# A change to a kernel

A Trainium2 kernel in Tile for eight cores. Each change is traced through the code before it is run; then its result is given, and at the end why.

## The inputs

From the reference program:

~~~python
kernel_name = 'mk_conv_preact_d1_conv_nchw768_a461b6'
_drawn_inputs = setup_float32
def setup_float32(seed: int = 0):
    np.random.seed(seed)
    _w = jnp.asarray
    def _rec_inputs():
        import jax
        import jax.numpy as jnp
        _gk = jax.random.key(0)
        x = -0.0001538 + 1 * jax.random.normal(jax.random.fold_in(_gk, 1), (8, 768, 32, 32), jnp.float32)
        return x
    x = _rec_inputs()
    def _L0_conv_setup():
        import jax, jax.numpy as jnp
        import numpy as np
        HEADS = 12
        key = jax.random.key(0)
        ks = jax.random.split(key, 5)
        B, C, H, W = (8, 768, 32, 32)
        s = 1.0 / np.sqrt(C)
        x = jax.random.normal(ks[0], (B, C, H, W), dtype=jnp.float32)
        Wq = jax.random.normal(ks[1], (C, C), dtype=jnp.float32) * s
        Wk = jax.random.normal(ks[2], (C, C), dtype=jnp.float32) * s
        Wv = jax.random.normal(ks[3], (C, C), dtype=jnp.float32) * s
        Wp = jax.random.normal(ks[4], (C, C), dtype=jnp.float32) * s
        return {'x': x, 'Wq': Wq, 'Wk': Wk, 'Wv': Wv, 'Wp': Wp}
    _L0_conv_all = _L0_conv_setup()
    _L0_conv_in = {k: v for k, v in _L0_conv_all.items() if k in ('Wq', 'Wk', 'Wv', 'Wp', )}
    del _L0_conv_all
    return {
        "x": x,
        "L0_conv_Wq": _L0_conv_in["Wq"],
        "L0_conv_Wk": _L0_conv_in["Wk"],
        "L0_conv_Wv": _L0_conv_in["Wv"],
        "L0_conv_Wp": _L0_conv_in["Wp"],
    }
def setup_float32(seed=0):
    import zlib
    import numpy as np
    out = dict(_drawn_inputs(seed))
    spreads = {}
    factors = {}
    for name, (base, spread) in spreads.items():
        noise = np.random.default_rng([zlib.crc32(name.encode()), seed]).standard_normal(out[name].shape)
        drawn = base * np.exp(spread * noise) if base else spread * noise
        out[name] = jnp.asarray(drawn.astype(out[name].dtype))
    for name, factor in factors.items():
        out[name] = (out[name] * factor).astype(out[name].dtype)
    return out
def setup_inputs():
    return {k: jnp.asarray(v).astype(jnp.bfloat16) for k, v in setup_float32(0).items()}
~~~

## The kernel

This version passes the check below.

~~~python
import ml_dtypes
import numpy as np
import concourse.bass as bass
import concourse.tile as tile
from concourse import mybir
from concourse.kernels.custom_comms.operand import get_peer_info
from concourse.libnrt import PhysicalAddress
from concourse.replica_groups import logical_to_physical_core_id
BF = mybir.dt.bfloat16
F32 = mybir.dt.float32
AF = mybir.ActivationFunctionType
ALU = mybir.AluOpType
ENG = mybir.EngineType
CHUNKS = [(0, 768), (768, 256)]
JP = 1
def input_shard_spec():
    return {"x": (("core_a", "core_b", "hbm"), None, None, None)}
def kernel(tc, ins, outs):
    nc = tc.nc
    xd = ins["x"].rearrange("o (p j) h w -> p (o j) (h w)", j=6)
    outd = outs[0].rearrange("b (p j) h w -> p b j (h w)", j=6)
    wd = {k: ins["L0_conv_W" + k] for k in "qkvp"}
    ident_d = nc.inline_tensor(np.eye(128).astype(ml_dtypes.bfloat16), name="ident_c")
    grp = np.kron(np.eye(32), np.full((4, 4), 1.0 / 24)).astype(np.float32)
    grp_d = nc.inline_tensor(grp, name="grp_c")
    from contextlib import ExitStack
    es = ExitStack()
    pers = es.enter_context(tc.sbuf_pool(name="pers", bufs=1))
    psS = es.enter_context(tc.psum_pool(name="psS", bufs=2))
    psV = es.enter_context(tc.psum_pool(name="psV", bufs=1))
    psM = es.enter_context(tc.psum_pool(name="psM", bufs=2))
    ptp = es.enter_context(tc.sbuf_pool(name="ptp", bufs=6))
    atp = es.enter_context(tc.sbuf_pool(name="atp", bufs=3))
    early = ExitStack()
    ep = early.enter_context(tc.sbuf_pool(name="early", bufs=1))
    x = pers.tile([128, 6, 1024], BF, name="x")
    ident = pers.tile([128, 128], BF, name="ident")
    G = pers.tile([128, 128], F32, name="G")
    kT = pers.tile([128, 6, 1024], BF, name="kT")
    qT = pers.tile([128, 6, 1024], BF, name="qT")
    V = pers.tile([128, 8, 12, 65], BF, name="V")
    aT = pers.tile([128, 6, 1024], BF, name="aT")
    WpT = pers.tile([128, 6, 768], BF, name="WpT")
    xn = ep.tile([128, 6, 1024], BF, name="xn")
    WT = {k: ep.tile([128, 6, 768], BF, name="WT" + k) for k in "qkv"}
    Wn = {k: ep.tile([128, 24, 192], BF, name="Wn" + k) for k in "kqvp"}
    def load_w(k, c0, c1, eng):
        for P in range(4):
            if k == "p":
                src = wd[k].rearrange("(C k) (ci P i) -> P k C ci i", k=32, P=4, i=32)[P]
                for ci in range(6):
                    eng.dma_start(out=Wn[k][32 * P : 32 * P + 32, c0:c1, 32 * ci : 32 * ci + 32], in_=src[:, c0:c1, ci, :])
            else:
                src = wd[k].rearrange("(C k) (P e) -> P k C e", k=32, P=4)[P]
                eng.dma_start(out=Wn[k][32 * P : 32 * P + 32, c0:c1, :], in_=src[:, c0:c1, :])
    Wf = {k: ep.tile([128, 768], BF, name="Wf" + k) for k in "kq"}
    nc.sync.dma_start(out=ident[:], in_=ident_d[:, :])
    for j in range(6):
        nc.sync.dma_start(out=x[:, j, :], in_=xd[:, j, :])
    for k in "kq":
        nc.sync.dma_start(out=Wf[k][:], in_=wd[k][0:128, :])
    nc.sync.dma_start(out=G[:], in_=grp_d[:, :])
    load_w("v", 0, 12, nc.sync)
    load_w("k", 4, 24, nc.sync)
    load_w("q", 4, 24, nc.sync)
    load_w("v", 12, 24, nc.sync)
    load_w("p", 0, 24, nc.sync)
    nc.gpsimd.memset(V[:, :, :, 64:65], 1.0)
    epst = pers.tile([128, 1], F32, name="epst")
    nc.gpsimd.memset(epst[:], 1e-5)
    warm = pers.tile([128, 1], F32, name="warm")
    nc.scalar.activation(warm[:], epst[:], AF.Sqrt)
    def wt_unit(k, t):
        def go():
            if k == "p":
                src = Wn[k][:, 4 * t : 4 * t + 4, :].rearrange("p C (j i) -> p j C i", j=6)
                dst = WpT
            else:
                src = Wn[k][:, 4 * t : 4 * t + 4, :].rearrange("p C (i j) -> p j C i", j=6)
                dst = WT[k]
            for j in range(6):
                nc.vector.transpose(dst[:, j, 128 * t : 128 * t + 128], src[:, j])
        return go
    DT, AT = (0, 2, 4, 5), (1, 3)
    st = pers.tile([128, 8, 6], F32, name="st")
    sa = pers.tile([128, 4], F32, name="sa")
    junk = ep.tile([128, 1024], BF, name="junk")
    for i, j in enumerate(DT):
        for h in range(2):
            nc.vector.bn_stats(st[:, 2 * i + h, :], x[:, j, 512 * h : 512 * h + 512])
    for i, j in enumerate(AT):
        nc.scalar.activation(junk[:], x[:, j, :], AF.Copy, accum_out=sa[:, i : i + 1])
        nc.scalar.activation(junk[:], x[:, j, :], AF.Square, accum_out=sa[:, 2 + i : 3 + i])
    for k in "kq":
        pm = psM.tile([128, 6, 128], BF, name="mt")
        for j in range(6):
            nc.tensor.transpose(pm[:, j, :], Wf[k][:, j:768:6], ident[:])
        nc.scalar.activation(WT[k][:, :, 0:128], pm[:], AF.Copy)
    sb = pers.tile([128, 2], F32, name="sb")
    nc.vector.tensor_reduce(sb[:], sa[:].rearrange("p (s i) -> p s i", i=2), axis=mybir.AxisListType.X, op=ALU.add)
    nc.vector.tensor_scalar(sb[:], sb[:], 1.0 / 1024, None, op0=ALU.mult)
    mv = pers.tile([128, 2], F32, name="mv")
    nc.vector.bn_aggr(mv[:], st[:])
    m2 = pers.tile([128, 2], F32, name="m2")
    nc.vector.scalar_tensor_tensor(mv[:, 1:2], mv[:, 0:1], mv[:, 0:1], mv[:, 1:2], op0=ALU.mult, op1=ALU.add)
    nc.vector.scalar_tensor_tensor(m2[:], mv[:], 4.0, sb[:], op0=ALU.mult, op1=ALU.add)
    gps = psV.tile([128, 2], F32, name="pv0")
    nc.tensor.matmul(gps[:], G[:], m2[:], start=True, stop=True)
    gs = pers.tile([128, 2], F32, name="gs")
    nc.vector.tensor_copy(gs[:], gps[:])
    nvar = pers.tile([128, 1], F32, name="nvar")
    nc.vector.scalar_tensor_tensor(nvar[:], gs[:, 0:1], gs[:, 0:1], gs[:, 1:2], op0=ALU.mult, op1=ALU.subtract)
    sd = pers.tile([128, 1], F32, name="sd")
    nc.scalar.activation(sd[:], nvar[:], AF.Sqrt, bias=epst[:], scale=-1.0)
    rstd = pers.tile([128, 1], F32, name="rstd")
    nc.vector.reciprocal(rstd[:], sd[:])
    nmr = pers.tile([128, 1], F32, name="nmr")
    nc.vector.scalar_tensor_tensor(nmr[:], gs[:, 0:1], -1.0, rstd[:], op0=ALU.mult, op1=ALU.mult)
    for j in range(6):
        if j in (2, 5):
            nc.scalar.activation(xn[:, j, :], x[:, j, :], AF.Identity, bias=nmr[:], scale=rstd[:])
        else:
            nc.vector.tensor_scalar(xn[:, j, :], x[:, j, :], gs[:, 0:1], rstd[:], op0=ALU.subtract, op1=ALU.mult)
    nc.scalar.activation(warm[:], epst[:], AF.Exp)
    def qk_unit(k, dst, pair, n0, w):
        def go():
            pm = psM.tile([128, w], F32, name="mt")
            for j in range(6):
                nc.tensor.matmul(pm[:], WT[k][:, j, pair * 128 : pair * 128 + 128], xn[:, j, n0 : n0 + w], start=j == 0, stop=j == 5)
            nc.vector.tensor_copy(dst[:, pair, n0 : n0 + w], pm[:])
        return go
    def v_unit(half, mt):
        def go():
            pm = psM.tile([128, 6, 64], F32, name="mt")
            for j in range(6):
                nc.tensor.matmul(pm[:], xn[:, j, mt * 128 : mt * 128 + 128], WT["v"][:, j, half * 384 : half * 384 + 384], start=j == 0, stop=j == 5)
            nc.vector.tensor_copy(V[:, mt, half * 6 : half * 6 + 6, 0:64], pm[:])
        return go
    macros = []
    for c, (n0, w) in enumerate(CHUNKS):
        nbs = w // 128
        for pair in range(6):
            blocks = [(mt, nb) for mt in range(8) for nb in range(nbs)]
            slots = [blocks[i : i + 4] for i in range(0, len(blocks), 4)]
            for i in range(0, len(slots), 2):
                macros.append((c, pair, slots[i : i + 2], i == 0, i + 2 >= len(slots)))
    first = {}
    last = {}
    fmt = {}
    for i, (c, pair, sl, _, _) in enumerate(macros):
        for q in sl:
            for mt, nb in q:
                fmt.setdefault((c, pair, mt), i)
    for i, (c, pair, _, _, _) in enumerate(macros):
        first.setdefault((c, pair), i)
        last[(c, pair)] = i
    fillers = []
    def add(dl, ea, cost, fn):
        fillers.append((dl, len(fillers), ea, cost, fn))
    for t in range(3):
        add(0.05, 0, 0, wt_unit("v", t))
    for t in range(3, 6):
        add(first[(0, 3)] - 3, 0, 0, wt_unit("v", t))
    for t in range(1, 6):
        add(first[(0, t)] - 2, 0, 0, wt_unit("k", t))
        add(first[(0, t)] - 2, 0, 0, wt_unit("q", t))
    for mt in range(8):
        add(fmt[(0, 0, mt)] + 1, 0, 1180, v_unit(0, mt))
    for mt in range(8):
        add(fmt[(0, 3, mt)] + 1, 0, 1180, v_unit(1, mt))
    for pair in range(6):
        f = first[(0, pair)]
        if pair:
            add(f, 0, 1580, qk_unit("k", kT, pair, 0, 512))
            add(f, 0, 1580, qk_unit("q", qT, pair, 0, 512))
            add(f, 0, 1580, qk_unit("q", qT, pair, 512, 512))
        add(fmt[(0, pair, 4)], 0, 1580, qk_unit("k", kT, pair, 512, 512))
    fillers = fillers
    late = []
    attn = {}
    def tr_unit(c, pair):
        n0, w = CHUNKS[c]
        nbs = w // 128
        def go():
            pm = psM.tile([128, w], BF, name="mt")
            for nb in range(nbs):
                nc.tensor.transpose(pm[:, nb * 128 : nb * 128 + 128], attn[(c, pair)][:, nb, :], ident[:])
            nc.vector.tensor_copy(aT[:, pair, n0 : n0 + w], pm[:])
        return go
    for c, (n0, w) in enumerate(CHUNKS):
        for pair in range(6):
            e = last[(c, pair)] + 2
            add(e + 0.5, e, 66 * w / 128, tr_unit(c, pair))
    for t in range(6):
        add(first[(1, 0)] - 14 + 2 * t, 12, 0, wt_unit("p", t))
    state = {}
    def S_mms(k):
        c, pair, slots, _, _ = macros[k]
        n0, w = CHUNKS[c]
        for si, sl in enumerate(slots):
            sp = psS.tile([128, 2, 512], F32, name="S")
            runs = []
            for i, (mt, nb) in enumerate(sl):
                if runs and runs[-1][0] == mt:
                    runs[-1][3] += 1
                else:
                    runs.append([mt, nb, i, 1])
            for mt, nb, i, cnt in runs:
                for h in range(2):
                    r = slice(64 * h, 64 * h + 64)
                    nc.tensor.matmul(
                        sp[:, h, i * 128 : (i + cnt) * 128],
                        kT[r, pair, mt * 128 : mt * 128 + 128],
                        qT[r, pair, n0 + nb * 128 : n0 + (nb + cnt) * 128],
                        start=True, stop=True,
                    )
            pt = ptp.tile([128, 2, 512], BF, name="PT")
            nc.scalar.activation(pt[:], sp[:], AF.Exp, scale=0.125)
            state[(k, si)] = pt
    pvt = {}
    def PV_mms(k):
        c, pair, slots, isf, isl = macros[k]
        n0, w = CHUNKS[c]
        nbs = w // 128
        if isf:
            pvt[0] = psV.tile([128, nbs, 65], F32, name="pv0")
            pvt[1] = psV.tile([128, nbs, 65], F32, name="pv1")
        for si, sl in enumerate(slots):
            pt = state.pop((k, si))
            for i, (mt, nb) in enumerate(sl):
                for h in range(2):
                    nc.tensor.matmul(
                        pvt[h][:, nb, :],
                        pt[:, h, i * 128 : i * 128 + 128],
                        V[:, mt, 2 * pair + h, :],
                        start=(mt == 0 and nb == 0), stop=(mt == 7 and nb == nbs - 1),
                        skip_group_check=True,
                    )
        if isl:
            at = atp.tile([128, nbs, 128], BF, name="attn")
            for h in range(2):
                rc = atp.tile([128, nbs, 1], F32, name="rc%d" % h)
                nc.vector.reciprocal(rc[:], pvt[h][:, :, 64:65])
                nc.vector.tensor_tensor(at[:, :, 64 * h : 64 * h + 64], pvt[h][:, :, 0:64], rc[:].to_broadcast([128, nbs, 64]), op=ALU.mult)
            attn[(c, pair)] = at
    def run_fillers(k, force=False):
        pass
    opened = {}
    def proj_unit(c, j, n0, w, ot, jj, off):
        def go():
            pm = psM.tile([128, w], F32, name="mt")
            for ci in range(6):
                nc.tensor.matmul(pm[:], WpT[:, ci, j : 768 : 6], aT[:, ci, n0 : n0 + w], start=ci == 0, stop=ci == 5)
            nc.vector.tensor_tensor(ot[:, jj, off : off + w], pm[:], x[:, j, n0 : n0 + w], op=ALU.add)
        return go
    ms = tc.manual_schedule(engines={ENG.PE, ENG.Activation})
    ms.__enter__()
    pk = psM.tile([128, 512], F32, name="mt")
    pq = psM.tile([128, 512], F32, name="mt")
    for j in (0, 1, 2, 3, 4, 5):
        nc.tensor.matmul(pk[:], WT["k"][:, j, 0:128], xn[:, j, 0:512], start=j == 0, stop=j == 5)
        nc.tensor.matmul(pq[:], WT["q"][:, j, 0:128], xn[:, j, 0:512], start=j == 0, stop=j == 5)
    nc.vector.tensor_copy(kT[:, 0, 0:512], pk[:])
    nc.scalar.activation(qT[:, 0, 0:512], pq[:], AF.Copy)
    qk_unit("q", qT, 0, 512, 512)()
    NM = len(macros)
    order = sorted(fillers)
    total = sum(f[3] for f in order)
    nph1 = first[(1, 0)]
    done_cost = 0.0
    def pump(k, lim, budget):
        used = 0.0
        while order:
            f = None
            for g in order:
                if g[2] <= k:
                    f = g
                    break
            if f is None:
                break
            if f[0] > lim and used >= budget:
                break
            order.remove(f)
            f[4]()
            used += f[3]
        return used
    ph1_cost = sum(f[3] for f in order if f[0] < nph1 + 1)
    for k in range(nph1):
        if k > 0:
            pass
        S_mms(k)
        if k > 0:
            PV_mms(k - 1)
        rem = sum(f[3] for f in order if f[0] < nph1)
        pump(k, k + 1, rem / (nph1 - k))
    pump(nph1, nph1, 0)
    early.close()
    lp = es.enter_context(tc.sbuf_pool(name="late", bufs=1))
    otp = es.enter_context(tc.sbuf_pool(name="otp", bufs=1))
    pieces = []
    for c, (n0, w) in enumerate(CHUNKS):
        for j0 in range(0, 6, JP):
            rv = lp.tile([128, 7, JP * w], BF, name="rv_%d_%d" % (c, j0))
            ot = otp.tile([128, JP, w], BF, name="ot_%d_%d" % (c, j0))
            pieces.append((c, j0, rv, ot))
    def add_proj(c):
        n0, w = CHUNKS[c]
        e = last[(c, 5)] + 2
        for c2, j0, rv, ot in pieces:
            if c2 != c:
                continue
            for jj in range(JP):
                for o in range(0, w, 512):
                    ww = min(512, w - o)
                    order.append((NM + 1, 10000 + len(order), e, 6 * ww * 0.513, proj_unit(c, j0 + jj, n0 + o, ww, ot, jj, o)))
    add_proj(0)
    order.sort()
    for k in range(nph1, NM):
        S_mms(k)
        PV_mms(k - 1)
        rem = sum(f[3] for f in order if f[2] < NM)
        pump(k, k + 1, rem / (NM - k))
    PV_mms(NM - 1)
    pump(NM + 10, NM + 10, 0)
    add_proj(1)
    pump(NM + 10, NM + 10, 0)
    ms.__exit__(None, None, None)
    with tc.collective(replica_groups=[list(range(8))], shared_outs=[p[2][:] for p in pieces], sems=len(pieces)) as cc:
        for arm in tc.SwitchCoreId([ENG.Pool, ENG.SP], n=128):
            r = arm.logical % 8
            base = arm.logical - r
            pas = [PhysicalAddress.from_phys(logical_to_physical_core_id(base + i, arm.node_id_4), node_id=arm.node_id_4) for i in range(8)]
            if r == 0:
                cc.wait_entry_barrier(synchronizes=[p[2][:] for p in pieces])
                infos = [get_peer_info(pas[i], pas[0]) for i in range(1, 8)]
                tot = sum(bin(i.peer_dma_mask).count("1") for i in infos)
                for i, (c, j0, rv, ot) in enumerate(pieces):
                    n0, w = CHUNKS[c]
                    for jj in range(JP):
                        nc.sync.dma_start(out=outd[:, 0, j0 + jj, n0 : n0 + w], in_=ot[:, jj, :])
                    cc.wait_inc(cc.sems[i], tot, acquire=[rv[:]])
                    for jj in range(JP):
                        nc.sync.dma_start(out=outd[:, 1:8, j0 + jj, n0 : n0 + w], in_=rv[:, :, jj * w : (jj + 1) * w])
            else:
                pi = get_peer_info(pas[r], pas[0])
                for i, (c, j0, rv, ot) in enumerate(pieces):
                    cc.remote_dma(rv[:, r - 1, :], ot[:].rearrange("p j n -> p (j n)"), remote_sem=cc.sems[i], pid=pi.peer_pid, routing_id=pi.peer_routing_id, dma_engine_mask=pi.peer_dma_mask)
    es.close()
~~~

## The check

Each version is built for the chip and then run in the instruction-level simulator with its race detector on. The run must end, and the outputs must be finite and agree with the reference within bounds. A version can fail by a data race, a semaphore race, a deadlock, NaN or inf, wrong values, a read of memory that it has not written, or a refusal by the build. The simulator fills memory that was never written with NaN and refuses most reads of bytes that still belong to an earlier tile. Tile gives a tile its slot at its first write; tiles of one tag take their slots in the order in which the code first writes them, while other ready work may be reordered; a deadlock over slots is found when the kernel is built. The race detector takes semaphore waits and drains, with what follows from them, as order. Queue order serves between TensorE's matmuls and transposes, except in the row-tile case below; on another engine it does not order a compute instruction's write after an earlier compute instruction's read, whatever the distance. It also counts as data races, when nothing orders them, two engines on one PSUM bank and 32-partition quadrant, reads included; two matmuls from different row tiles of one tiling mode into one bank and quadrant; and two Pool instructions in which different Q7 cores both read or both write the same 16 partitions, the cores being counted from each operand's start partition. A wait on an engine's compute instruction covers its earlier compute instructions. Most reads of SBUF or PSUM bytes last written under another tensor's name are refused, padding included.

## Change 1, to the kernel above

~~~diff
--- before.py
+++ after.py
@@ -1,18 +1,21 @@
+from contextlib import ExitStack
 import ml_dtypes
 import numpy as np
 import concourse.bass as bass
 import concourse.tile as tile
-from concourse import mybir
+from concourse import bass_isa, mybir
 from concourse.kernels.custom_comms.operand import get_peer_info
 from concourse.libnrt import PhysicalAddress
 from concourse.replica_groups import logical_to_physical_core_id
 BF = mybir.dt.bfloat16
 F32 = mybir.dt.float32
+I32 = mybir.dt.int32
 AF = mybir.ActivationFunctionType
 ALU = mybir.AluOpType
+AX = mybir.AxisListType
 ENG = mybir.EngineType
-CHUNKS = [(0, 768), (768, 256)]
-JP = 1
+CHUNKS = [(0, 512), (512, 256), (768, 256)]
+SAFE = 1120.0
 def input_shard_spec():
     return {"x": (("core_a", "core_b", "hbm"), None, None, None)}
 def kernel(tc, ins, outs):
@@ -23,14 +26,15 @@
     ident_d = nc.inline_tensor(np.eye(128).astype(ml_dtypes.bfloat16), name="ident_c")
     grp = np.kron(np.eye(32), np.full((4, 4), 1.0 / 24)).astype(np.float32)
     grp_d = nc.inline_tensor(grp, name="grp_c")
-    from contextlib import ExitStack
     es = ExitStack()
     pers = es.enter_context(tc.sbuf_pool(name="pers", bufs=1))
     psS = es.enter_context(tc.psum_pool(name="psS", bufs=2))
     psV = es.enter_context(tc.psum_pool(name="psV", bufs=1))
     psM = es.enter_context(tc.psum_pool(name="psM", bufs=2))
     ptp = es.enter_context(tc.sbuf_pool(name="ptp", bufs=6))
-    atp = es.enter_context(tc.sbuf_pool(name="atp", bufs=3))
+    atp = es.enter_context(tc.sbuf_pool(name="atp", bufs=7))
+    smp = es.enter_context(tc.sbuf_pool(name="smp", bufs=2))
+    xsp = es.enter_context(tc.sbuf_pool(name="xsp", bufs=1))
     early = ExitStack()
     ep = early.enter_context(tc.sbuf_pool(name="early", bufs=1))
     x = pers.tile([128, 6, 1024], BF, name="x")
@@ -41,35 +45,49 @@
     V = pers.tile([128, 8, 12, 65], BF, name="V")
     aT = pers.tile([128, 6, 1024], BF, name="aT")
     WpT = pers.tile([128, 6, 768], BF, name="WpT")
-    xn = ep.tile([128, 6, 1024], BF, name="xn")
-    WT = {k: ep.tile([128, 6, 768], BF, name="WT" + k) for k in "qkv"}
+    xn = pers.tile([128, 6, 1024], BF, name="xn")
+    WT = {"q": pers.tile([128, 6, 768], BF, name="WTq")}
+    for k in "kv":
+        WT[k] = ep.tile([128, 6, 768], BF, name="WT" + k)
     Wn = {k: ep.tile([128, 24, 192], BF, name="Wn" + k) for k in "kqvp"}
-    def load_w(k, c0, c1, eng):
+    ok = pers.tile([128, 3, 6], F32, name="ok")
+    okc = pers.tile([128, 3], F32, name="okc")
+    flag = {c: pers.tile([128, 1], I32, name="flag%d" % c) for c in (0, 1)}
+    kn = pers.tile([128, 6], F32, name="kn")
+    def load_w(k, c0, c1):
         for P in range(4):
             if k == "p":
                 src = wd[k].rearrange("(C k) (ci P i) -> P k C ci i", k=32, P=4, i=32)[P]
                 for ci in range(6):
-                    eng.dma_start(out=Wn[k][32 * P : 32 * P + 32, c0:c1, 32 * ci : 32 * ci + 32], in_=src[:, c0:c1, ci, :])
+                    nc.sync.dma_start(out=Wn[k][32 * P : 32 * P + 32, c0:c1, 32 * ci : 32 * ci + 32], in_=src[:, c0:c1, ci, :])
             else:
                 src = wd[k].rearrange("(C k) (P e) -> P k C e", k=32, P=4)[P]
-                eng.dma_start(out=Wn[k][32 * P : 32 * P + 32, c0:c1, :], in_=src[:, c0:c1, :])
-    Wf = {k: ep.tile([128, 768], BF, name="Wf" + k) for k in "kq"}
+                nc.sync.dma_start(out=Wn[k][32 * P : 32 * P + 32, c0:c1, :], in_=src[:, c0:c1, :])
+    PEW = [("k", 0), ("q", 0), ("v", 0), ("v", 1), ("v", 2)]
+    Wf = {u: ep.tile([128, 768], BF, name="Wf%s%d" % u) for u in PEW}
     nc.sync.dma_start(out=ident[:], in_=ident_d[:, :])
     for j in range(6):
         nc.sync.dma_start(out=x[:, j, :], in_=xd[:, j, :])
-    for k in "kq":
-        nc.sync.dma_start(out=Wf[k][:], in_=wd[k][0:128, :])
+    for k, t in PEW[:2]:
+        nc.sync.dma_start(out=Wf[(k, t)][:], in_=wd[k][128 * t : 128 * t + 128, :])
     nc.sync.dma_start(out=G[:], in_=grp_d[:, :])
-    load_w("v", 0, 12, nc.sync)
-    load_w("k", 4, 24, nc.sync)
-    load_w("q", 4, 24, nc.sync)
-    load_w("v", 12, 24, nc.sync)
-    load_w("p", 0, 24, nc.sync)
-    nc.gpsimd.memset(V[:, :, :, 64:65], 1.0)
+    for k, t in PEW[2:]:
+        nc.sync.dma_start(out=Wf[(k, t)][:], in_=wd[k][128 * t : 128 * t + 128, :])
+    load_w("k", 4, 24)
+    load_w("q", 4, 24)
+    load_w("v", 12, 24)
+    load_w("p", 0, 24)
     epst = pers.tile([128, 1], F32, name="epst")
     nc.gpsimd.memset(epst[:], 1e-5)
     warm = pers.tile([128, 1], F32, name="warm")
     nc.scalar.activation(warm[:], epst[:], AF.Sqrt)
+    sel = {"k": pers.tile([128, 2], BF, name="selk"), "q": pers.tile([128, 2], BF, name="selq")}
+    for k, val in (("k", 1.0), ("q", 64.0)):
+        nc.gpsimd.memset(sel[k][:], 0.0)
+        for h in range(2):
+            nc.gpsimd.memset(sel[k][64 * h : 64 * h + 64, h : h + 1], val)
+    nc.gpsimd.memset(V[:, :, :, 64:65], 1.0)
+    nc.gpsimd.memset(aT[:], 0.0)
     def wt_unit(k, t):
         def go():
             if k == "p":
@@ -81,6 +99,8 @@
             for j in range(6):
                 nc.vector.transpose(dst[:, j, 128 * t : 128 * t + 128], src[:, j])
         return go
+    ms = tc.manual_schedule(engines={ENG.PE, ENG.Activation})
+    ms.__enter__()
     DT, AT = (0, 2, 4, 5), (1, 3)
     st = pers.tile([128, 8, 6], F32, name="st")
     sa = pers.tile([128, 4], F32, name="sa")
@@ -91,13 +111,24 @@
     for i, j in enumerate(AT):
         nc.scalar.activation(junk[:], x[:, j, :], AF.Copy, accum_out=sa[:, i : i + 1])
         nc.scalar.activation(junk[:], x[:, j, :], AF.Square, accum_out=sa[:, 2 + i : 3 + i])
-    for k in "kq":
-        pm = psM.tile([128, 6, 128], BF, name="mt")
+    wu = psV.tile([128, 512], F32, name="pv1")
+    def warm_pe(n):
+        for _ in range(n):
+            nc.tensor.matmul(wu[:], ident[:], x[:, 0, 0:512], start=True, stop=True)
+    def pe_wt(u, pool, name):
+        k, t = u
+        pm = pool.tile([128, 6, 128], BF, name=name)
         for j in range(6):
-            nc.tensor.transpose(pm[:, j, :], Wf[k][:, j:768:6], ident[:])
-        nc.scalar.activation(WT[k][:, :, 0:128], pm[:], AF.Copy)
+            nc.tensor.transpose(pm[:, j, :], Wf[u][:, j:768:6], ident[:])
+        return WT[k][:, :, 128 * t : 128 * t + 128], pm[:]
+    warm_pe(10)
+    for u in PEW[:2]:
+        d, s = pe_wt(u, psM, "mt")
+        nc.scalar.activation(d, s, AF.Copy)
+    vw = [pe_wt(PEW[2], psS, "S"), pe_wt(PEW[3], psS, "S")]
+    nc.scalar.activation(*vw[0], AF.Copy)
     sb = pers.tile([128, 2], F32, name="sb")
-    nc.vector.tensor_reduce(sb[:], sa[:].rearrange("p (s i) -> p s i", i=2), axis=mybir.AxisListType.X, op=ALU.add)
+    nc.vector.tensor_reduce(sb[:], sa[:].rearrange("p (s i) -> p s i", i=2), axis=AX.X, op=ALU.add)
     nc.vector.tensor_scalar(sb[:], sb[:], 1.0 / 1024, None, op0=ALU.mult)
     mv = pers.tile([128, 2], F32, name="mv")
     nc.vector.bn_aggr(mv[:], st[:])
@@ -106,6 +137,7 @@
     nc.vector.scalar_tensor_tensor(m2[:], mv[:], 4.0, sb[:], op0=ALU.mult, op1=ALU.add)
     gps = psV.tile([128, 2], F32, name="pv0")
     nc.tensor.matmul(gps[:], G[:], m2[:], start=True, stop=True)
+    warm_pe(4)
     gs = pers.tile([128, 2], F32, name="gs")
     nc.vector.tensor_copy(gs[:], gps[:])
     nvar = pers.tile([128, 1], F32, name="nvar")
@@ -116,18 +148,27 @@
     nc.vector.reciprocal(rstd[:], sd[:])
     nmr = pers.tile([128, 1], F32, name="nmr")
     nc.vector.scalar_tensor_tensor(nmr[:], gs[:, 0:1], -1.0, rstd[:], op0=ALU.mult, op1=ALU.mult)
-    for j in range(6):
-        if j in (2, 5):
-            nc.scalar.activation(xn[:, j, :], x[:, j, :], AF.Identity, bias=nmr[:], scale=rstd[:])
-        else:
-            nc.vector.tensor_scalar(xn[:, j, :], x[:, j, :], gs[:, 0:1], rstd[:], op0=ALU.subtract, op1=ALU.mult)
+    XO = (0, 1, 2, 3, 4, 5)
+    for h in range(2):
+        cs = slice(512 * h, 512 * h + 512)
+        for j in XO:
+            if j in (2, 5):
+                nc.scalar.activation(xn[:, j, cs], x[:, j, cs], AF.Identity, bias=nmr[:], scale=rstd[:])
+            else:
+                nc.vector.tensor_scalar(xn[:, j, cs], x[:, j, cs], gs[:, 0:1], rstd[:], op0=ALU.subtract, op1=ALU.mult)
+    nc.scalar.activation(*vw[1], AF.Copy)
     nc.scalar.activation(warm[:], epst[:], AF.Exp)
-    def qk_unit(k, dst, pair, n0, w):
+    def evac_k(pair, n0, w, pm):
+        nc.vector.tensor_copy(kT[:, pair, n0 : n0 + w], pm)
+    def evac_q(pair, n0, w, pm):
+        nc.scalar.activation(qT[:, pair, n0 : n0 + w], pm, AF.Copy, scale=0.125)
+    def qk_unit(k, pair, n0, w):
         def go():
             pm = psM.tile([128, w], F32, name="mt")
             for j in range(6):
                 nc.tensor.matmul(pm[:], WT[k][:, j, pair * 128 : pair * 128 + 128], xn[:, j, n0 : n0 + w], start=j == 0, stop=j == 5)
-            nc.vector.tensor_copy(dst[:, pair, n0 : n0 + w], pm[:])
+            (evac_k if k == "k" else evac_q)(pair, n0, w, pm[:])
+            sq_unit(k, pair, n0, w)
         return go
     def v_unit(half, mt):
         def go():
@@ -136,6 +177,82 @@
                 nc.tensor.matmul(pm[:], xn[:, j, mt * 128 : mt * 128 + 128], WT["v"][:, j, half * 384 : half * 384 + 384], start=j == 0, stop=j == 5)
             nc.vector.tensor_copy(V[:, mt, half * 6 : half * 6 + 6, 0:64], pm[:])
         return go
+    sqs = {}
+    def sq_unit(k, pair, n0, w):
+        t = smp.tile([128, w], BF, name="sq%s%d" % (k, n0))
+        src = (kT if k == "k" else qT)[:, pair, n0 : n0 + w]
+        nc.vector.tensor_tensor(t[:], src, src, op=ALU.mult)
+        sqs[(k, pair, n0)] = t
+    def norm_unit(pair):
+        def go():
+            pm = psM.tile([128, 24], F32, name="mt")
+            for i, (k, n0) in enumerate((("k", 0), ("k", 512), ("q", 0))):
+                for b in range(4):
+                    o = 8 * i + 2 * b
+                    nc.tensor.matmul(pm[:, o : o + 2], sqs[(k, pair, n0)][:, 128 * b : 128 * b + 128], sel[k][:], start=True, stop=True)
+            m = smp.tile([128, 2], F32, name="nm")
+            nc.vector.tensor_reduce(m[:, 0:1], pm[:, 0:16], axis=AX.X, op=ALU.max)
+            nc.vector.tensor_reduce(m[:, 1:2], pm[:, 16:24], axis=AX.X, op=ALU.max)
+            a = smp.tile([128, 2], F32, name="na")
+            nc.gpsimd.partition_all_reduce(a[:], m[:], 128, bass_isa.ReduceOp.max)
+            nc.vector.tensor_scalar(ok[:, 0, pair : pair + 1], a[:, 0:1], a[:, 1:2], SAFE, op0=ALU.add, op1=ALU.is_le)
+            nc.vector.tensor_copy(kn[:, pair : pair + 1], a[:, 0:1])
+        return go
+    def norm_hi_unit(pair):
+        def go():
+            pm = psM.tile([128, 2, 4], F32, name="mt")
+            for b in range(4):
+                nc.tensor.matmul(pm[:, b // 2, 2 * (b % 2) : 2 * (b % 2) + 2], sqs[("q", pair, 512)][:, 128 * b : 128 * b + 128], sel["q"][:], start=True, stop=True)
+            m = smp.tile([128, 2], F32, name="nm")
+            nc.vector.tensor_reduce(m[:], pm[:], axis=AX.X, op=ALU.max)
+            a = smp.tile([128, 2], F32, name="na")
+            nc.gpsimd.partition_all_reduce(a[:], m[:], 128, bass_isa.ReduceOp.max)
+            nc.vector.tensor_scalar(ok[:, 1:3, pair], a[:], kn[:, pair : pair + 1], SAFE, op0=ALU.add, op1=ALU.is_le)
+        return go
+    def exact(n0, w):
+        for pair in range(6):
+            for nb in range(w // 128):
+                ns = slice(n0 + nb * 128, n0 + nb * 128 + 128)
+                at = smp.tile([128, 128], BF, name="xat")
+                for h in range(2):
+                    r = slice(64 * h, 64 * h + 64)
+                    sp = [psM.tile([128, 512], F32, name="mt") for _ in range(2)]
+                    mx = smp.tile([128, 2], F32, name="mx")
+                    z = smp.tile([128, 2], F32, name="z")
+                    for i in range(2):
+                        nc.tensor.matmul(sp[i][:], qT[r, pair, ns], kT[r, pair, 512 * i : 512 * i + 512], start=True, stop=True)
+                        nc.vector.tensor_reduce(mx[:, i : i + 1], sp[i][:], axis=AX.X, op=ALU.max)
+                    nm = smp.tile([128, 1], F32, name="xnm")
+                    nc.vector.tensor_scalar(nm[:], mx[:, 0:1], mx[:, 1:2], -1.0, op0=ALU.max, op1=ALU.mult)
+                    p = xsp.tile([128, 2, 512], BF, name="xp")
+                    for i in range(2):
+                        nc.scalar.activation(p[:, i, :], sp[i][:], AF.Exp, bias=nm[:], accum_out=z[:, i : i + 1])
+                    tp = psM.tile([128, 8, 128], BF, name="mt")
+                    for mt in range(8):
+                        nc.tensor.transpose(tp[:, mt, :], p[:, mt // 4, 128 * (mt % 4) : 128 * (mt % 4) + 128], ident[:])
+                    pt = xsp.tile([128, 8, 128], BF, name="xpt")
+                    nc.vector.tensor_copy(pt[:], tp[:])
+                    o = psM.tile([128, 64], F32, name="mt")
+                    for mt in range(8):
+                        nc.tensor.matmul(o[:], pt[:, mt, :], V[:, mt, 2 * pair + h, 0:64], start=mt == 0, stop=mt == 7)
+                    rz = smp.tile([128, 1], F32, name="xrz")
+                    nc.vector.tensor_tensor(rz[:], z[:, 0:1], z[:, 1:2], op=ALU.add)
+                    nc.vector.reciprocal(rz[:], rz[:])
+                    nc.vector.tensor_scalar(at[:, r], o[:], rz[:], None, op0=ALU.mult)
+                tq = psM.tile([128, 128], BF, name="mt")
+                nc.tensor.transpose(tq[:], at[:], ident[:])
+                nc.vector.tensor_copy(aT[:, pair, ns], tq[:])
+    def guard(g, cs):
+        with_c = [CHUNKS[c] for c in cs]
+        nc.vector.tensor_reduce(okc[:, cs[0] : cs[-1] + 1], ok[:, cs[0] : cs[-1] + 1, :], axis=AX.X, op=ALU.min)
+        if len(cs) > 1:
+            nc.vector.tensor_reduce(okc[:, cs[0] : cs[0] + 1], okc[:, cs[0] : cs[-1] + 1], axis=AX.X, op=ALU.min)
+            for c in cs[1:]:
+                nc.vector.tensor_copy(okc[:, c : c + 1], okc[:, cs[0] : cs[0] + 1])
+        nc.vector.tensor_copy(flag[g][:], okc[:, cs[0] : cs[0] + 1])
+        v = nc.values_load(flag[g][0:1, 0:1], engines=(ENG.PE, ENG.Activation, ENG.DVE), min_val=0, max_val=1)
+        with tc.If(v == 0, preferred_fallthrough_block=False):
+            exact(with_c[0][0], sum(w for _, w in with_c))
     macros = []
     for c, (n0, w) in enumerate(CHUNKS):
         nbs = w // 128
@@ -144,40 +261,45 @@
             slots = [blocks[i : i + 4] for i in range(0, len(blocks), 4)]
             for i in range(0, len(slots), 2):
                 macros.append((c, pair, slots[i : i + 2], i == 0, i + 2 >= len(slots)))
-    first = {}
-    last = {}
-    fmt = {}
+    NM = len(macros)
+    first, last, fmt = {}, {}, {}
     for i, (c, pair, sl, _, _) in enumerate(macros):
+        first.setdefault((c, pair), i)
+        last[(c, pair)] = i
         for q in sl:
             for mt, nb in q:
                 fmt.setdefault((c, pair, mt), i)
-    for i, (c, pair, _, _, _) in enumerate(macros):
-        first.setdefault((c, pair), i)
-        last[(c, pair)] = i
-    fillers = []
+    nph1 = first[(1, 0)]
+    order = []
     def add(dl, ea, cost, fn):
-        fillers.append((dl, len(fillers), ea, cost, fn))
-    for t in range(3):
-        add(0.05, 0, 0, wt_unit("v", t))
-    for t in range(3, 6):
-        add(first[(0, 3)] - 3, 0, 0, wt_unit("v", t))
+        order.append((dl, len(order) + 1000 * len(state), ea, cost, fn))
+    state, pvt, attn = {}, {}, {}
+    seq = []
     for t in range(1, 6):
-        add(first[(0, t)] - 2, 0, 0, wt_unit("k", t))
-        add(first[(0, t)] - 2, 0, 0, wt_unit("q", t))
-    for mt in range(8):
+        seq += [("k", t), ("q", t)]
+        if t == 2:
+            seq += [("v", 3), ("v", 4), ("v", 5)]
+    seq += [("p", t) for t in range(6)]
+    for i, (k, t) in enumerate(seq):
+        add(0.9 * i + (1 if i else 0), max(0, int(0.9 * i)), 0, wt_unit(k, t))
+    for mt in range(2, 8):
         add(fmt[(0, 0, mt)] + 1, 0, 1180, v_unit(0, mt))
     for mt in range(8):
-        add(fmt[(0, 3, mt)] + 1, 0, 1180, v_unit(1, mt))
+        add(fmt[(0, 3, mt)] + 0.9, 0, 1180, v_unit(1, mt))
     for pair in range(6):
         f = first[(0, pair)]
         if pair:
-            add(f, 0, 1580, qk_unit("k", kT, pair, 0, 512))
-            add(f, 0, 1580, qk_unit("q", qT, pair, 0, 512))
-            add(f, 0, 1580, qk_unit("q", qT, pair, 512, 512))
-        add(fmt[(0, pair, 4)], 0, 1580, qk_unit("k", kT, pair, 512, 512))
-    fillers = fillers
-    late = []
-    attn = {}
+            add(f - 2, max(0, f - 6), 1580, qk_unit("k", pair, 0, 512))
+            add(f - 2, max(0, f - 6), 1580, qk_unit("k", pair, 512, 512))
+            add(f - 2, max(0, f - 6), 1580, qk_unit("q", pair, 0, 512))
+            add(f - 1, f - 2, 350, norm_unit(pair))
+        f = first[(1, pair)]
+        add(f - 2, f - 4, 1580, qk_unit("q", pair, 512, 512))
+        add(f - 1, f - 2, 120, norm_hi_unit(pair))
+    G0 = first[(0, 5)] + 1
+    add(G0, G0, 0, lambda: guard(0, [0]))
+    G1 = first[(1, 5)] + 1
+    add(G1, G1, 0, lambda: guard(1, [1, 2]))
     def tr_unit(c, pair):
         n0, w = CHUNKS[c]
         nbs = w // 128
@@ -185,15 +307,13 @@
             pm = psM.tile([128, w], BF, name="mt")
             for nb in range(nbs):
                 nc.tensor.transpose(pm[:, nb * 128 : nb * 128 + 128], attn[(c, pair)][:, nb, :], ident[:])
-            nc.vector.tensor_copy(aT[:, pair, n0 : n0 + w], pm[:])
+            d = aT[:, pair, n0 : n0 + w]
+            nc.vector.scalar_tensor_tensor(d, pm[:], okc[:, c : c + 1], d, op0=ALU.mult, op1=ALU.add)
         return go
     for c, (n0, w) in enumerate(CHUNKS):
         for pair in range(6):
-            e = last[(c, pair)] + 2
+            e = max(last[(c, pair)] + 2, G0 + 1 if c == 0 else G1 + 1)
             add(e + 0.5, e, 66 * w / 128, tr_unit(c, pair))
-    for t in range(6):
-        add(first[(1, 0)] - 14 + 2 * t, 12, 0, wt_unit("p", t))
-    state = {}
     def S_mms(k):
         c, pair, slots, _, _ = macros[k]
         n0, w = CHUNKS[c]
@@ -215,9 +335,8 @@
                         start=True, stop=True,
                     )
             pt = ptp.tile([128, 2, 512], BF, name="PT")
-            nc.scalar.activation(pt[:], sp[:], AF.Exp, scale=0.125)
+            nc.scalar.activation(pt[:], sp[:], AF.Exp, scale=ok[:, c, pair : pair + 1])
             state[(k, si)] = pt
-    pvt = {}
     def PV_mms(k):
         c, pair, slots, isf, isl = macros[k]
         n0, w = CHUNKS[c]
@@ -239,110 +358,88 @@
         if isl:
             at = atp.tile([128, nbs, 128], BF, name="attn")
             for h in range(2):
-                rc = atp.tile([128, nbs, 1], F32, name="rc%d" % h)
+                rc = smp.tile([128, nbs, 1], F32, name="rc%d" % h)
                 nc.vector.reciprocal(rc[:], pvt[h][:, :, 64:65])
                 nc.vector.tensor_tensor(at[:, :, 64 * h : 64 * h + 64], pvt[h][:, :, 0:64], rc[:].to_broadcast([128, nbs, 64]), op=ALU.mult)
             attn[(c, pair)] = at
-    def run_fillers(k, force=False):
-        pass
-    opened = {}
-    def proj_unit(c, j, n0, w, ot, jj, off):
+    def proj_unit(c, j, n0, w):
         def go():
             pm = psM.tile([128, w], F32, name="mt")
             for ci in range(6):
                 nc.tensor.matmul(pm[:], WpT[:, ci, j : 768 : 6], aT[:, ci, n0 : n0 + w], start=ci == 0, stop=ci == 5)
-            nc.vector.tensor_tensor(ot[:, jj, off : off + w], pm[:], x[:, j, n0 : n0 + w], op=ALU.add)
-        return go
-    ms = tc.manual_schedule(engines={ENG.PE, ENG.Activation})
-    ms.__enter__()
+            nc.vector.tensor_tensor(x[:, j, n0 : n0 + w], pm[:], x[:, j, n0 : n0 + w], op=ALU.add)
+        return go
     pk = psM.tile([128, 512], F32, name="mt")
     pq = psM.tile([128, 512], F32, name="mt")
-    for j in (0, 1, 2, 3, 4, 5):
+    for j in XO:
         nc.tensor.matmul(pk[:], WT["k"][:, j, 0:128], xn[:, j, 0:512], start=j == 0, stop=j == 5)
         nc.tensor.matmul(pq[:], WT["q"][:, j, 0:128], xn[:, j, 0:512], start=j == 0, stop=j == 5)
-    nc.vector.tensor_copy(kT[:, 0, 0:512], pk[:])
-    nc.scalar.activation(qT[:, 0, 0:512], pq[:], AF.Copy)
-    qk_unit("q", qT, 0, 512, 512)()
-    NM = len(macros)
-    order = sorted(fillers)
-    total = sum(f[3] for f in order)
-    nph1 = first[(1, 0)]
-    done_cost = 0.0
+    evac_k(0, 0, 512, pk[:])
+    evac_q(0, 0, 512, pq[:])
+    sq_unit("k", 0, 0, 512)
+    sq_unit("q", 0, 0, 512)
+    d, s = pe_wt(PEW[4], psS, "S")
+    nc.vector.tensor_copy(d, s)
+    qk_unit("k", 0, 512, 512)()
+    wt_unit(*seq[0])()
+    order.remove(min(order))
+    v_unit(0, 0)()
+    v_unit(0, 1)()
+    norm_unit(0)()
     def pump(k, lim, budget):
         used = 0.0
-        while order:
-            f = None
-            for g in order:
-                if g[2] <= k:
-                    f = g
-                    break
-            if f is None:
-                break
-            if f[0] > lim and used >= budget:
+        while True:
+            order.sort()
+            f = next((g for g in order if g[2] <= k), None)
+            if f is None or (f[0] > lim and used >= budget):
                 break
             order.remove(f)
             f[4]()
             used += f[3]
-        return used
-    ph1_cost = sum(f[3] for f in order if f[0] < nph1 + 1)
-    for k in range(nph1):
-        if k > 0:
-            pass
+    rvs = {}
+    for k in range(NM):
+        if k == nph1:
+            early.close()
+            lp = es.enter_context(tc.sbuf_pool(name="late", bufs=1))
+            for c, (n0, w) in enumerate(CHUNKS):
+                for j in range(6):
+                    rvs[(c, j)] = lp.tile([128, 7, w], BF, name="rv_%d_%d" % (c, j))
+        for c in (0, 1):
+            if k == last[(c, 5)] + 2:
+                for j in range(6):
+                    add(NM + 1, k, 6 * CHUNKS[c][1] * 0.513, proj_unit(c, j, *CHUNKS[c]))
         S_mms(k)
-        if k > 0:
+        if k:
             PV_mms(k - 1)
-        rem = sum(f[3] for f in order if f[0] < nph1)
-        pump(k, k + 1, rem / (nph1 - k))
-    pump(nph1, nph1, 0)
-    early.close()
-    lp = es.enter_context(tc.sbuf_pool(name="late", bufs=1))
-    otp = es.enter_context(tc.sbuf_pool(name="otp", bufs=1))
-    pieces = []
-    for c, (n0, w) in enumerate(CHUNKS):
-        for j0 in range(0, 6, JP):
-            rv = lp.tile([128, 7, JP * w], BF, name="rv_%d_%d" % (c, j0))
-            ot = otp.tile([128, JP, w], BF, name="ot_%d_%d" % (c, j0))
-            pieces.append((c, j0, rv, ot))
-    def add_proj(c):
-        n0, w = CHUNKS[c]
-        e = last[(c, 5)] + 2
-        for c2, j0, rv, ot in pieces:
-            if c2 != c:
-                continue
-            for jj in range(JP):
-                for o in range(0, w, 512):
-                    ww = min(512, w - o)
-                    order.append((NM + 1, 10000 + len(order), e, 6 * ww * 0.513, proj_unit(c, j0 + jj, n0 + o, ww, ot, jj, o)))
-    add_proj(0)
-    order.sort()
-    for k in range(nph1, NM):
-        S_mms(k)
-        PV_mms(k - 1)
-        rem = sum(f[3] for f in order if f[2] < NM)
-        pump(k, k + 1, rem / (NM - k))
+        if k < nph1:
+            rem = sum(f[3] for f in order if f[0] < nph1)
+            pump(k, k + 1, rem / (nph1 - k))
+        else:
+            rem = sum(f[3] for f in order if f[2] < NM)
+            pump(k, k + 1, rem / (NM - k))
     PV_mms(NM - 1)
     pump(NM + 10, NM + 10, 0)
-    add_proj(1)
-    pump(NM + 10, NM + 10, 0)
+    for j in range(6):
+        proj_unit(2, j, *CHUNKS[2])()
     ms.__exit__(None, None, None)
-    with tc.collective(replica_groups=[list(range(8))], shared_outs=[p[2][:] for p in pieces], sems=len(pieces)) as cc:
+    pieces = [(c, j) for c in range(len(CHUNKS)) for j in range(6)]
+    with tc.collective(replica_groups=[list(range(8))], shared_outs=[rvs[p][:] for p in pieces], sems=len(pieces)) as cc:
         for arm in tc.SwitchCoreId([ENG.Pool, ENG.SP], n=128):
             r = arm.logical % 8
             base = arm.logical - r
             pas = [PhysicalAddress.from_phys(logical_to_physical_core_id(base + i, arm.node_id_4), node_id=arm.node_id_4) for i in range(8)]
             if r == 0:
-                cc.wait_entry_barrier(synchronizes=[p[2][:] for p in pieces])
+                cc.wait_entry_barrier(synchronizes=[rvs[p][:] for p in pieces])
                 infos = [get_peer_info(pas[i], pas[0]) for i in range(1, 8)]
                 tot = sum(bin(i.peer_dma_mask).count("1") for i in infos)
-                for i, (c, j0, rv, ot) in enumerate(pieces):
+                for i, (c, j) in enumerate(pieces):
                     n0, w = CHUNKS[c]
-                    for jj in range(JP):
-                        nc.sync.dma_start(out=outd[:, 0, j0 + jj, n0 : n0 + w], in_=ot[:, jj, :])
-                    cc.wait_inc(cc.sems[i], tot, acquire=[rv[:]])
-                    for jj in range(JP):
-                        nc.sync.dma_start(out=outd[:, 1:8, j0 + jj, n0 : n0 + w], in_=rv[:, :, jj * w : (jj + 1) * w])
+                    nc.sync.dma_start(out=outd[:, 0, j, n0 : n0 + w], in_=x[:, j, n0 : n0 + w])
+                    cc.wait_inc(cc.sems[i], tot, acquire=[rvs[(c, j)][:]])
+                    nc.sync.dma_start(out=outd[:, 1:8, j, n0 : n0 + w], in_=rvs[(c, j)][:])
             else:
                 pi = get_peer_info(pas[r], pas[0])
-                for i, (c, j0, rv, ot) in enumerate(pieces):
-                    cc.remote_dma(rv[:, r - 1, :], ot[:].rearrange("p j n -> p (j n)"), remote_sem=cc.sems[i], pid=pi.peer_pid, routing_id=pi.peer_routing_id, dma_engine_mask=pi.peer_dma_mask)
+                for i, (c, j) in enumerate(pieces):
+                    n0, w = CHUNKS[c]
+                    cc.remote_dma(rvs[(c, j)][:, r - 1, :], x[:, j, n0 : n0 + w], remote_sem=cc.sems[i], pid=pi.peer_pid, routing_id=pi.peer_routing_id, dma_engine_mask=pi.peer_dma_mask)
     es.close()
~~~

### Trace

1. The diff, in order.
 - Imports and constants: three chunks (512, 256, 256), `SAFE`.
 - Pools: `atp` 7 slots, new `smp` (2) and `xsp` (1). `xn` and `WTq` move to `pers`; new `ok`, `okc`, `flag`, `kn`.
 - Loads: five `Wf` blocks; `v` loaded by `Wn` only from row block 12.
 - Pool engine: `selk`, `selq` memsets, some at partition 64; `V` ones; `aT` zeroed.
 - `manual_schedule` opens earlier; `warm_pe` writes tag `pv1`; `pe_wt` uses `mt` and `S`.
 - `evac_q` scales by 0.125; squares, `norm_unit`, `norm_hi_unit`, `exact`, `guard`.
 - Filler deadlines, `tr_unit` as multiply-add onto `aT`, Exp scale from `ok`.
 - Projection adds into `x` in place; `ot` goes; 18 pieces are sent from `x`.

2. PSUM. `psS` has 2 slots of 2 banks, `psV` 2 tags of one bank, `psM` 2 banks: 8 in all. `tp` [128,8,128] BF is 2048 bytes, one bank. `wu` is 2048 bytes in `pv1`; PE alone writes it and the next `pv1` tile comes after its release. The third `pe_wt` on `S` needs `vw[0]` released, and `nc.scalar.activation(*vw[0], AF.Copy)` precedes it. No cycle here.

3. Do several `start=True` matmuls in one `norm_unit` bank spoil each other? Each is a one-matmul group on its own two columns. The Trainium skill's PSUM page states that `first_mm` clears bits and not data, so finished columns stand. All 24 (or 8) columns are written before the reductions read them.

4. Does a filler read weights before they are written? Macros per pair are 4, 2, 2; `nph1` = 24, `NM` = 48. Weight units have earliest trips `int(0.9*i)`: k3 6, q3 7. `qk_unit("q",3)` is eligible at 6, before q3, so the budget decides.
 - Costs with deadline under 24 start at 44990. k=0: budget 1875; q1, two v units (2360). k=1: three forced qk (4740). k=2: k2, two v, norm 1 (2710). k=3: q2, two v (2360). k=4: v3, v4, two qk of pair 2 (3160). k=5: the third (1580).
 - k=6: budget 28080/18 = 1560. v5, norm 2 (350), k3, then the first k unit of pair 3 brings 1930 and stops. The q unit is not reached.
 - k=7 runs q3 first, then one qk (1580 ≥ 1538). k=8: k4 and the q unit of pair 3, after q3. k=9: q4, k5, then `v_unit(1,0)` and `(1,1)`, with v3 to v5 already written. k=10 runs q5; pair 5 is eligible only from 14. p5 runs by trip 17.
 The order of reads and writes holds.

5. Is `ok` written before Exp reads it? `norm_unit(p)` has deadline 4p-1 and is forced at 4p-2; `S_mms` first needs it at 4p. `norm_hi_unit(0)` is forced at 22 for macro 24, and pair 5 at 32 for 34. `guard(0)` at 21 and `guard(1)` at 35 find all six columns.

6. Slots. The `sq` tags hold at most two pairs, since norm p is forced at 4p-2, when pair p+1 first becomes eligible. `attn` holds at most six of chunk 1 until trips 36 and 37, plus at most one other; 7 slots suffice. In `exact` the `mt` sequence sp, sp, tp, o (and tq after both heads) frees each slot by Exp, a copy or, for `o`, the `tensor_scalar` before its next writer.

7. Values. k norms squared plus q norms squared (64 times the scaled squares) are near 64 each on average, so the bound 1120 is met and `ok` is 1. `aT` is zero before `tr_unit` adds, so `d` reads written bytes under its own name. `tensor_scalar` and `activation` take [128,1] scalars. `pm` is the only PSUM tensor input of the multiply-add. The skipped `exact` changes nothing.

8. Space after `early.close()`, rounding tiles to 32 bytes per partition. `pers`: 93120 large plus 832 small = 93952. `ptp` 12288; `atp` 7168; `smp` 2 × 4608 = 9216; `xsp` 4096: total 126720. `late`: 43008 + 21504 + 21504 = 86016. The sum is 212736; about 212,800 is usable. It fits by about 100 bytes. The early phase, 126720 + 65024 = 191744, also fits.

9. Among the new Pool writes: `nc.gpsimd.memset(sel[k][:], 0.0)` and `nc.gpsimd.memset(sel[k][64 * h : 64 * h + 64, h : h + 1], val)`. With cores counted from the operand's start, the full memset has core 4 on partitions 64 to 79, while the h=1 memset starts at 64 and has core 0 there. Cores 5, 6, 7 against 1, 2, 3 likewise. Are the two ordered? The GPSIMD page of the Trainium skill states that consecutive Pool instructions are not a barrier between the cores. Within `selk` the overlapping bytes give a write-after-write dependency, for which Tile may put a wait.

10. Next pair: `selk[64:128, 1:2]` followed by `memset(selq[:], 0.0)`. These are different tensors, so no tracked dependency asks for a wait, yet core 0 writes partitions 64 to 79 in the first and core 4 in the second. By the check's rule, different cores writing the same 16 partitions are a race without shared bytes. The same holds for `selq[64:128]` against the following `V` and `aT` memsets, which start at 0. No printed line puts a wait or drain between them, and the Pool engine is outside `manual_schedule`. In the earlier kernel every Pool memset started at partition 0, so core and partition always agreed.

11. Collective: `x` slices [128, w] go to `rvs[(c, j)][:, r - 1, :]`, same width; core 0 waits each semaphore with `acquire` on the matching buffer. Names and shapes agree, and 18 pieces have 18 semaphores.

12. Weighing. Filler order, slots, PSUM and values close. The space sum closes narrowly and rests on the rounding. The remaining fault is the set of Pool memsets at partition 64 beside those at 0, met early in the run with no ordering line between separate tensors. The forecast is a data race; the doubt is whether a wait not printed lies between those memsets.

Verdict before the run: it fails with a data race (chance of passing: 40 in 100).

### Result

The version passed the check.

## Why change 1 passed

A near version deadlocked:

~~~text
concourse.bass_interp.DeadlockException: Deadlock detected!
Tile sqq0_1457 (needed by I-1458, InstTensorTensor from kernel.py::183) is waiting for a slot of tag 'sqq0' (without tag= or offset=, a tile's tag is its name) of pool 'smp' (bufs=2); all of that tag's slots are held by sqq0_1378, sqq0_1414.
Tile PT_1510 (needed by I-1501, BassTileConditionalBlock from kernel.py::249) is waiting for a slot of tag 'PT' (without tag= or offset=, a tile's tag is its name) of pool 'ptp' (bufs=6); only 2 of that tag's slots are held (by PT_1462, PT_1467), but this control-flow block can't start until as many are free as its body uses.
[cut]
~~~

From that version to this one:

~~~diff
--- before.py
+++ after.py
@@ -33,6 +33,7 @@
     psM = es.enter_context(tc.psum_pool(name="psM", bufs=2))
     ptp = es.enter_context(tc.sbuf_pool(name="ptp", bufs=6))
-    atp = es.enter_context(tc.sbuf_pool(name="atp", bufs=8))
+    atp = es.enter_context(tc.sbuf_pool(name="atp", bufs=7))
     smp = es.enter_context(tc.sbuf_pool(name="smp", bufs=2))
+    xsp = es.enter_context(tc.sbuf_pool(name="xsp", bufs=1))
     early = ExitStack()
     ep = early.enter_context(tc.sbuf_pool(name="early", bufs=1))
@@ -179,5 +180,5 @@
     sqs = {}
     def sq_unit(k, pair, n0, w):
-        t = smp.tile([128, w], BF, name="sq%s%d" % (k, n0 if k == "k" else 0))
+        t = smp.tile([128, w], BF, name="sq%s%d" % (k, n0))
         src = (kT if k == "k" else qT)[:, pair, n0 : n0 + w]
         nc.vector.tensor_tensor(t[:], src, src, op=ALU.mult)
@@ -213,26 +214,30 @@
             for nb in range(w // 128):
                 ns = slice(n0 + nb * 128, n0 + nb * 128 + 128)
-                at = atp.tile([128, 128], BF, name="xat")
+                at = smp.tile([128, 128], BF, name="xat")
                 for h in range(2):
                     r = slice(64 * h, 64 * h + 64)
-                    sp = psS.tile([128, 2, 512], F32, name="S")
+                    sp = [psM.tile([128, 512], F32, name="mt") for _ in range(2)]
+                    mx = smp.tile([128, 2], F32, name="mx")
+                    z = smp.tile([128, 2], F32, name="z")
                     for i in range(2):
-                        nc.tensor.matmul(sp[:, i, :], qT[r, pair, ns], kT[r, pair, 512 * i : 512 * i + 512], start=True, stop=True)
-                    mx = smp.tile([128, 1], F32, name="mx")
-                    nc.vector.tensor_reduce(mx[:], sp[:], axis=AX.XY, op=ALU.max)
-                    nc.vector.tensor_scalar(mx[:], mx[:], -1.0, None, op0=ALU.mult)
-                    z = smp.tile([128, 1], F32, name="z")
-                    p = ptp.tile([128, 2, 512], BF, name="PT")
-                    nc.scalar.activation(p[:], sp[:], AF.Exp, bias=mx[:], accum_out=z[:])
+                        nc.tensor.matmul(sp[i][:], qT[r, pair, ns], kT[r, pair, 512 * i : 512 * i + 512], start=True, stop=True)
+                        nc.vector.tensor_reduce(mx[:, i : i + 1], sp[i][:], axis=AX.X, op=ALU.max)
+                    nm = smp.tile([128, 1], F32, name="xnm")
+                    nc.vector.tensor_scalar(nm[:], mx[:, 0:1], mx[:, 1:2], -1.0, op0=ALU.max, op1=ALU.mult)
+                    p = xsp.tile([128, 2, 512], BF, name="xp")
+                    for i in range(2):
+                        nc.scalar.activation(p[:, i, :], sp[i][:], AF.Exp, bias=nm[:], accum_out=z[:, i : i + 1])
                     tp = psM.tile([128, 8, 128], BF, name="mt")
                     for mt in range(8):
                         nc.tensor.transpose(tp[:, mt, :], p[:, mt // 4, 128 * (mt % 4) : 128 * (mt % 4) + 128], ident[:])
-                    pt = ptp.tile([128, 8, 128], BF, name="PT")
+                    pt = xsp.tile([128, 8, 128], BF, name="xpt")
                     nc.vector.tensor_copy(pt[:], tp[:])
                     o = psM.tile([128, 64], F32, name="mt")
                     for mt in range(8):
                         nc.tensor.matmul(o[:], pt[:, mt, :], V[:, mt, 2 * pair + h, 0:64], start=mt == 0, stop=mt == 7)
-                    nc.vector.reciprocal(z[:], z[:])
-                    nc.vector.tensor_scalar(at[:, r], o[:], z[:], None, op0=ALU.mult)
+                    rz = smp.tile([128, 1], F32, name="xrz")
+                    nc.vector.tensor_tensor(rz[:], z[:, 0:1], z[:, 1:2], op=ALU.add)
+                    nc.vector.reciprocal(rz[:], rz[:])
+                    nc.vector.tensor_scalar(at[:, r], o[:], rz[:], None, op0=ALU.mult)
                 tq = psM.tile([128, 128], BF, name="mt")
                 nc.tensor.transpose(tq[:], at[:], ident[:])
@@ -285,10 +290,10 @@
         f = first[(0, pair)]
         if pair:
-            add(f - 2, 0, 1580, qk_unit("k", pair, 0, 512))
-            add(f - 2, 0, 1580, qk_unit("k", pair, 512, 512))
-            add(f - 2, 0, 1580, qk_unit("q", pair, 0, 512))
+            add(f - 2, max(0, f - 6), 1580, qk_unit("k", pair, 0, 512))
+            add(f - 2, max(0, f - 6), 1580, qk_unit("k", pair, 512, 512))
+            add(f - 2, max(0, f - 6), 1580, qk_unit("q", pair, 0, 512))
             add(f - 1, f - 2, 350, norm_unit(pair))
         f = first[(1, pair)]
-        add(f - 2, 0, 1580, qk_unit("q", pair, 512, 512))
+        add(f - 2, f - 4, 1580, qk_unit("q", pair, 512, 512))
         add(f - 1, f - 2, 120, norm_hi_unit(pair))
     G0 = first[(0, 5)] + 1
~~~

The place most likely to break is `guard(0, [0])`, which puts an If block into the PE and Activation order. At trip 21, `S_mms(21)` has written two `PT` tiles, which only `PV_mms(21)` at trip 22 reads, after the block. The near version's `exact` also took tag `PT`. Its message gives the deciding rule: the block cannot start until as many slots are free as its body uses. Two were held. `PV_mms(20)`, ahead of the block, reads those of macro 20, and the earlier PV calls read the older ones, so these are those of macro 21, and block and PV waited on each other. Here `p` and `pt` come from `xsp`, as `xp` and `xpt`. `sp` comes from `psM`, whose earlier tiles are consumed by copies or reductions that need nothing after the block.

The message's other line concerns `sqq0`. There both query halves shared that tag and upper-half units were eligible from trip 0, though `norm_hi_unit(0)` cannot run before trip 22. Whether that wait was a cause or stood behind the block, the message does not show. Here the tags are `sqq0` and `sqq512`, and the limits `max(0, f - 6)` and `f - 4` bound them. At trip 22, norm_hi 0 (deadline 23) precedes the pair 1 query unit (24); at trip 24, norm_hi 1 precedes pair 2. At most two squares live per tag.

On a chip. No chip run of this version is shown, and a pass in the simulator leaves that open.

The trace in hindsight. Step 10 went wrong: "No printed line puts a wait or drain between them". Tile generates the semaphores, so an unprinted wait proves nothing. Step 10 itself noted that Pool lies outside `manual_schedule`, so even the source order of the memsets was not fixed. The hazard of two cores on the same 16 partitions is real. The run found no unordered pair, but which generated wait ensured that is not shown.

Step 6 checked the `mt` sequence inside `exact`, but no step asked what the If block needs free at its start, or which `PT` tiles are alive at trip 21. `p = xsp.tile([128, 2, 512], BF, name="xp")` beside `pt = ptp.tile([128, 2, 512], BF, name="PT")` would have closed it. Step 6 also bounded the squares by `norm_unit` alone, leaving out `sqq512`, which `norm_hi_unit` frees. Its conclusion of two still holds.

To carry over. When a Tile change adds an If block amid manually ordered engines, list each tag its body allocates and check that no tile of that tag is waiting for a reader issued after the block. Do not call a Pool hazard unordered merely because Tile's generated waits are not printed.
